# A change to a kernel

A Trainium2 kernel in Tile for eight cores. Each change is traced through the code before it is run; then its result is given, and at the end why.

## The reference

~~~python
import numpy as np
import jax
import jax.numpy as jnp
def _softmax(x, axis=-1):
    return jax.nn.softmax(x, axis=axis)
def _gelu(x):
    return jax.nn.gelu(x, approximate=True)
def _silu(x):
    return jax.nn.silu(x)
def _sigmoid(x):
    return jax.nn.sigmoid(x)
def _layernorm(x, axis=-1, eps=1e-05):
    m = jnp.mean(x, axis=axis, keepdims=True)
    v = jnp.var(x, axis=axis, keepdims=True)
    return (x - m) / jnp.sqrt(v + eps)
def _scatter_add(tgt, idx, src, axis=0):
    return tgt.at[idx].add(src)
def _segment_sum(src, seg, n):
    return jax.ops.segment_sum(src, seg, n)
kernel_name = 'mk_adaln_d1_jaxref_r4_e0b12a'
def setup_float32(seed: int=0):
    np.random.seed(seed)
    _w = jnp.asarray
    def _L0_attn_setup():
        import jax, jax.numpy as jnp
        import numpy as np
        key = jax.random.key(0)
        k1, k2, k3 = jax.random.split(key, 3)
        N, S, D = (8, 512, 256)
        x = jax.random.normal(k1, (N, S, D), dtype=jnp.float32)
        std = np.sqrt(2.0 / D).astype(np.float32)
        w_lhs = jax.random.normal(k2, (1, 1, D), dtype=jnp.float32) * std
        w_rhs = jax.random.normal(k3, (1, 1, D), dtype=jnp.float32) * std
        return {'x': x, 'w_lhs': w_lhs, 'w_rhs': w_rhs}
    _L0_attn_in = _L0_attn_setup()
    def _L0_ffn_setup():
        import jax, jax.numpy as jnp
        import numpy as np
        HIDDEN = 256
        INTER = 1024
        key = jax.random.key(0)
        k1, k2, k3, k4, k5 = jax.random.split(key, 5)
        hidden_states = jax.random.normal(k1, (4, 512, HIDDEN), dtype=jnp.float32)
        W1 = jax.random.normal(k2, (HIDDEN, INTER), dtype=jnp.float32) * (1.0 / np.sqrt(HIDDEN))
        b1 = jax.random.normal(k3, (INTER,), dtype=jnp.float32) * 0.02
        W2 = jax.random.normal(k4, (INTER, HIDDEN), dtype=jnp.float32) * (1.0 / np.sqrt(INTER))
        b2 = jax.random.normal(k5, (HIDDEN,), dtype=jnp.float32) * 0.02
        return {'hidden_states': hidden_states, 'W1': W1, 'b1': b1, 'W2': W2, 'b2': b2}
    _L0_ffn_in = _L0_ffn_setup()
    _L0_c = _w((lambda *s: np.random.randn(*s).astype(np.float32) * 0.05)(8, 256))
    _L0_wmod = _w((lambda *s: np.random.randn(*s).astype(np.float32) * 0.05)(256, 6 * 256) * 256 ** (-0.5))
    _d = {'L0_attn_x': _L0_attn_in['x'], 'L0_attn_w_lhs': _L0_attn_in['w_lhs'], 'L0_attn_w_rhs': _L0_attn_in['w_rhs'], 'L0_ffn_W1': _L0_ffn_in['W1'], 'L0_ffn_b1': _L0_ffn_in['b1'], 'L0_ffn_W2': _L0_ffn_in['W2'], 'L0_ffn_b2': _L0_ffn_in['b2'], 'L0_c': _L0_c, 'L0_wmod': _L0_wmod}
    _x0 = _d['L0_attn_x']
    _d['L0_attn_x'] = jax.random.normal(jax.random.fold_in(jax.random.key(0), 1), (8, 1024, 256), dtype=_x0.dtype)
    del _x0
    return _d
def reference_float32(L0_attn_x, L0_attn_w_lhs, L0_attn_w_rhs, L0_ffn_W1, L0_ffn_b1, L0_ffn_W2, L0_ffn_b2, L0_c, L0_wmod):
    def _L0_attn_ref(x, w_lhs, w_rhs):
        import jax, jax.numpy as jnp
        import numpy as np
        lhs = x * w_lhs
        rhs = x * w_rhs
        scores = jnp.einsum('nsd,ntd->nst', lhs, rhs)
        attn = jax.nn.softmax(scores, axis=2)
        return jnp.einsum('nst,ntd->nsd', attn, x)
    def _L0_ffn_ref(hidden_states, W1, b1, W2, b2):
        import jax, jax.numpy as jnp
        import numpy as np
        HIDDEN = 256
        INTER = 1024
        h = jax.nn.relu(jnp.einsum('bsh,hi->bsi', hidden_states, W1) + b1)
        return jnp.einsum('bsi,ih->bsh', h, W2) + b2
    x = L0_attn_x
    mod = (_silu(L0_c) @ L0_wmod).reshape(L0_c.shape[0], 6, 1, -1)
    sa, ca, ga, sb, cb, gb = (mod[:, 0], mod[:, 1], mod[:, 2], mod[:, 3], mod[:, 4], mod[:, 5])
    ga = (2 * (ga >= 0) - 1) * jnp.maximum(jnp.abs(ga), 0.25)
    gb = (2 * (gb >= 0) - 1) * jnp.maximum(jnp.abs(gb), 0.25)
    h = _layernorm(x, axis=-1) * (1 + ca) + sa
    x = x + ga * _L0_attn_ref(h, L0_attn_w_lhs, L0_attn_w_rhs)
    h = _layernorm(x, axis=-1) * (1 + cb) + sb
    x = x + gb * _L0_ffn_ref(h, L0_ffn_W1, L0_ffn_b1, L0_ffn_W2, L0_ffn_b2)
    return x
_drawn_inputs = setup_float32
def setup_float32(seed=0):
    import zlib
    import numpy as np
    out = dict(_drawn_inputs(seed))
    spreads = {}
    factors = {'L0_attn_w_lhs': 8.0, 'L0_attn_w_rhs': 8.0, 'L0_ffn_b1': 8.0, 'L0_ffn_b2': 8.0}
    for name, (base, spread) in spreads.items():
        noise = np.random.default_rng([zlib.crc32(name.encode()), seed]).standard_normal(out[name].shape)
        drawn = base * np.exp(spread * noise) if base else spread * noise
        out[name] = jnp.asarray(drawn.astype(out[name].dtype))
    for name, factor in factors.items():
        out[name] = (out[name] * factor).astype(out[name].dtype)
    return out
def setup_inputs():
    return {k: jnp.asarray(v).astype(jnp.bfloat16) for k, v in setup_float32(0).items()}
def reference(**inputs):
    out = reference_float32(**{k: v.astype(jnp.float32) for k, v in inputs.items()})
    return jax.tree.map(lambda v: v.astype(jnp.bfloat16), out)
~~~

## The kernel

This version passes the check below.

~~~python
from concourse import bass, mybir
from concourse.libnrt import PhysicalAddress, logical_to_physical_core_id, get_dma_mask_from_physical
from concourse.masks import make_identity
ET = mybir.EngineType
ALU = mybir.AluOpType
ACT = mybir.ActivationFunctionType
AX = mybir.AxisListType
BF = mybir.dt.bfloat16
F32 = mybir.dt.float32
def input_shard_spec():
    return {"L0_attn_x": (("core_a", "core_b", "hbm"), None, None),
            "L0_c": (("core_a", "core_b", "hbm"), None)}
def gather_to_rank0(tc, cc, srcs, slots, ov):
    nc = tc.nc
    for arm in tc.SwitchCoreId(engines=[ET.Pool, ET.SP], n=256):
        base = arm.logical - arm.logical % 8
        r = arm.logical % 8
        node = arm.pa.node_id
        root = PhysicalAddress.from_phys(logical_to_physical_core_id(base, node), node)
        if r == 0:
            cc.wait_entry_barrier(synchronizes=[])
            total = 0
            for q in range(1, 8):
                total += bin(get_dma_mask_from_physical(logical_to_physical_core_id(base + q, node), root.phys)).count("1")
            for j in range(len(srcs)):
                if j < len(srcs) - 1:
                    nc.sync.dma_start(out=ov[:, 0, j, :], in_=srcs[j][:])
                if j == len(srcs) - 2:
                    nc.sync.dma_start(out=ov[:, 0, j + 1, :], in_=srcs[j + 1][:])
                cc.wait_inc(cc.sems[j], total, acquire=[slots[j][:]])
                nc.sync.dma_start(out=ov[:, 1:8, j, :], in_=slots[j][:, 1:8, :])
        else:
            mask = get_dma_mask_from_physical(arm.pa.phys, root.phys)
            for j in range(len(srcs)):
                cc.remote_dma(slots[j][:, r, :], srcs[j][:], remote_sem=cc.sems[j],
                              pid=root.pnc, routing_id=root.rid, dma_engine_mask=mask)
def kernel(tc, ins, outs):
    nc = tc.nc
    x, out = ins["L0_attn_x"], outs[0]
    NB = 8
    TOP, SHIFT, VSCALE = 84.0, 78.0, 2.0 ** -10
    ov = out[:, :, :].rearrange("r (p j) d -> p r j d", j=NB)
    xv = x[0, :, :].rearrange("(p j) d -> p j d", j=NB)
    with tc.sbuf_pool(name="const", bufs=1) as cp, \
            tc.sbuf_pool(name="work", bufs=2) as wp, \
            tc.psum_pool(name="psV", bufs=2) as psV, \
            tc.psum_pool(name="psT", bufs=2) as psT:
        psS_scope = tc.psum_pool(name="psS", bufs=2)
        psS = psS_scope.__enter__()
        slots = [cp.tile([128, 8, 256], BF, name=f"ev{j}") for j in range(NB)]
        res = [cp.tile([128, 256], BF, name=f"res{j}") for j in range(NB)]
        with tc.collective(replica_groups=[list(range(8))], shared_outs=[e[:] for e in slots], sems=NB) as cc:
            with tc.manual_schedule(engines={ET.PE, ET.Activation, ET.DVE, ET.Pool, ET.SP}):
                cT = cp.tile([128, 2], BF, name="cT")
                wlr = cp.tile([128, 2, 2], BF, name="wlr")
                nc.scalar.dma_start(out=cT[:], in_=ins["L0_c"][0, :].rearrange("(k p) -> p k", p=128))
                nc.scalar.preload_act_table_set("natural_log_exp_and_others")
                xa = cp.tile([128, 8, 256], BF, name="xa")
                wm = [cp.tile([128, 2, 512], BF, name=f"wm{h}") for h in range(3)]
                wmv = ins["L0_wmod"][:, :].rearrange("(k p) n -> p k n", p=128)
                w1 = cp.tile([128, 2, 1024], BF, name="w1")
                w2 = cp.tile([128, 8, 256], BF, name="w2")
                b1 = cp.tile([128, 8], BF, name="b1")
                b2 = cp.tile([128, 2], BF, name="b2")
                nc.sync.dma_start(out=xa[:, 0:2, :], in_=xv[:, 0:2, :])
                nc.sync.dma_start(out=xa[:, 2:4, :], in_=xv[:, 2:4, :])
                nc.sync.dma_start(out=wlr[:, 0, :], in_=ins["L0_attn_w_lhs"][0, 0, :].rearrange("(k p) -> p k", p=128))
                nc.sync.dma_start(out=wlr[:, 1, :], in_=ins["L0_attn_w_rhs"][0, 0, :].rearrange("(k p) -> p k", p=128))
                nc.sync.dma_start(out=wm[0][:], in_=wmv[:, :, 0:512])
                nc.sync.dma_start(out=wm[1][:], in_=wmv[:, :, 512:1024])
                nc.sync.dma_start(out=wm[2][:], in_=wmv[:, :, 1024:1536])
                nc.sync.dma_start(out=xa[:, 4:8, :], in_=xv[:, 4:8, :])
                nc.sync.dma_start(out=b2[:], in_=ins["L0_ffn_b2"][:].rearrange("(k p) -> p k", p=128))
                nc.sync.dma_start(out=w2[:], in_=ins["L0_ffn_W2"][:, :].rearrange("(k p) n -> p k n", p=128))
                nc.sync.dma_start(out=w1[:], in_=ins["L0_ffn_W1"][:, :].rearrange("(k p) n -> p k n", p=128))
                nc.sync.dma_start(out=b1[:], in_=ins["L0_ffn_b1"][:].rearrange("(k p) -> p k", p=128))
                zero = cp.tile([128, 512], BF, name="zero")
                nc.vector.memset(zero[:], 0.0)
                ident = cp.tile([128, 128], BF, name="ident")
                make_identity(nc, ident[:])
                eps = cp.tile([128, 1], F32, name="eps")
                nc.vector.memset(eps[:], 1e-5)
                one = cp.tile([128, 1], F32, name="one")
                nc.vector.memset(one[:], 1.0)
                ones = cp.tile([128, 128], BF, name="ones")
                nc.gpsimd.memset(ones[:], 1.0)
                vv = cp.tile([128, NB, 257], BF, name="vv")
                nc.gpsimd.memset(vv[:, :, 256:257], VSCALE)
                pw = psS.tile([128, 2, 512], F32, name="pw", tag="a")
                for n in range(11):
                    nc.tensor.matmul(pw[:, 0, :], lhsT=zero[:, 0:128], rhs=zero[:], start=True, stop=True)
                st = cp.tile([128, 8, 6], F32, name="st")
                mv = cp.tile([128, 8, 2], F32, name="mv")
                rs = cp.tile([128, 8], F32, name="rs")
                xn = [cp.tile([128, 256], BF, name=f"xn{i}") for i in range(NB)]
                def stats(*blocks):
                    for i in blocks:
                        nc.vector.bn_stats(out=st[:, i, :], in_=xa[:, i, :])
                    for i in blocks:
                        nc.vector.bn_aggr(out=mv[:, i, :], in_=st[:, i, :])
                def normalise(i):
                    nc.vector.tensor_scalar(out=xn[i][:], in0=xa[:, i, :], scalar1=mv[:, i, 0:1],
                                            scalar2=rs[:, i:i + 1], op0=ALU.subtract, op1=ALU.mult)
                def rstd(a, b):
                    nc.scalar.activation(out=rs[:, a:b], in_=mv[:, a:b, 1], func=ACT.Ln, bias=eps[:])
                    nc.scalar.activation(out=rs[:, a:b], in_=rs[:, a:b], func=ACT.Exp, scale=-0.5)
                u = cp.tile([128, 2], F32, name="u")
                ua = cp.tile([128, 2], F32, name="ua")
                sgn = cp.tile([128, 2], F32, name="sgn")
                th = cp.tile([128, 2], F32, name="th")
                sc = cp.tile([128, 2], BF, name="sc")
                nc.gpsimd.tensor_scalar(out=th[:], in0=cT[:], scalar1=-80.0, scalar2=None, op0=ALU.max)
                nc.scalar.activation(out=th[:], in_=th[:], func=ACT.Exp, scale=-1.0)
                nc.scalar.activation(out=th[:], in_=th[:], func=ACT.Ln, bias=one[:])
                nc.scalar.activation(out=th[:], in_=th[:], func=ACT.Exp, scale=-1.0)
                nc.gpsimd.tensor_tensor(out=u[:], in0=wlr[:, 0, :], in1=wlr[:, 1, :], op=ALU.mult)
                nc.gpsimd.tensor_scalar(out=sgn[:], in0=u[:], scalar1=0.0, scalar2=2.0, op0=ALU.is_ge, op1=ALU.mult)
                nc.gpsimd.tensor_tensor(out=sc[:], in0=th[:], in1=cT[:], op=ALU.mult)
                nc.gpsimd.tensor_scalar(out=sgn[:], in0=sgn[:], scalar1=1.0, scalar2=None, op0=ALU.subtract)
                nc.gpsimd.tensor_tensor(out=ua[:], in0=u[:], in1=sgn[:], op=ALU.mult)
                nc.gpsimd.tensor_scalar(out=ua[:], in0=ua[:], scalar1=1e-37, scalar2=None, op0=ALU.max)
                mod = cp.tile([128, 6, 2], F32, name="mod")
                def columns(name, *parts):
                    pm = psV.tile([128, 4 * len(parts)], F32, name=name, tag="v")
                    for q, h in enumerate(parts):
                        for col in range(4):
                            c = 4 * q + col
                            for k in range(2):
                                nc.tensor.matmul(pm[:, c:c + 1], lhsT=wm[h][:, k, col * 128:(col + 1) * 128],
                                                 rhs=sc[:, k:k + 1], start=(k == 0), stop=(k == 1))
                    return pm
                stats(0, 1)
                rstd(0, 2)
                stats(2, 3)
                rstd(2, 4)
                nc.scalar.activation(out=ua[:], in_=ua[:], func=ACT.Ln)
                nc.scalar.activation(out=ua[:], in_=ua[:], func=ACT.Exp, scale=0.5)
                pm = columns("pm0", 0)
                normalise(0)
                normalise(1)
                normalise(2)
                normalise(3)
                ab = cp.tile([128, 2, 2], F32, name="ab")
                nc.vector.tensor_tensor(out=ab[:, 0, :], in0=pm[:, 0:2], in1=ua[:], op=ALU.mult)
                nc.vector.scalar_tensor_tensor(out=ab[:, 1, :], in0=pm[:, 2:4], scalar=1.0, in1=ua[:], op0=ALU.add, op1=ALU.mult)
                nc.vector.tensor_copy(out=mod[:, 0:2, :].rearrange("p a b -> p (a b)"), in_=pm[:])
                aT = [cp.tile([128, 2, 512], BF, name=f"aT{h}") for h in range(2)]
                bT = cp.tile([128, 2, 1024], BF, name="bT")
                sq = [cp.tile([128, 2, 512], BF, name=f"sq{h}") for h in range(2)]
                nb = [cp.tile([128, 1], F32, name=f"nb{h}") for h in range(2)]
                def transposes(h):
                    pts = [psT.tile([128, 512], BF, name=f"ptx{h}{k}", tag="t") for k in range(2)]
                    for j in range(4):
                        for k in range(2):
                            nc.tensor.transpose(pts[k][:, j * 128:(j + 1) * 128], xn[h * 4 + j][:, k * 128:(k + 1) * 128], ident[:])
                    return pts
                def fill_a(h, k, pts, engine):
                    if engine == "A":
                        nc.scalar.activation(out=aT[h][:, k, :], in_=pts[k][:], func=ACT.Identity, bias=ab[:, 0, k:k + 1], scale=ab[:, 1, k:k + 1])
                    else:
                        nc.vector.tensor_scalar(out=aT[h][:, k, :], in0=pts[k][:], scalar1=ab[:, 1, k:k + 1], scalar2=ab[:, 0, k:k + 1],
                                                op0=ALU.mult, op1=ALU.add)
                def fill_b(h, k):
                    nc.vector.tensor_scalar(out=bT[:, k, h * 512:(h + 1) * 512], in0=aT[h][:, k, :], scalar1=sgn[:, k:k + 1], scalar2=None, op0=ALU.mult)
                def norms(h):
                    pn = psV.tile([128, 512], F32, name=f"pn{h}", tag="v")
                    for k in range(2):
                        nc.tensor.matmul(pn[:], lhsT=ones[:], rhs=sq[h][:, k, :], start=(k == 0), stop=(k == 1))
                    return pn
                def largest(h, pn):
                    nc.vector.tensor_reduce(out=nb[h][:], in_=pn[:], axis=AX.X, op=ALU.max, negate=True)
                P = cp.tile([128, NB, 1024], BF, name="P")
                def pair_scores(i, n):
                    ps = psS.tile([128, 2, 512], F32, name=f"S{i}{n}", tag="a")
                    for k in (1, 0):
                        for q in range(2):
                            nc.tensor.matmul(ps[:, q, :], lhsT=bT[:, k, (i + q) * 128:(i + q + 1) * 128], rhs=aT[n][:, k, :],
                                             start=(k == 1), stop=(k == 0))
                    return ps
                def pair_exponent(i, n, ps, shift):
                    nc.scalar.activation(out=P[:, i:i + 2, n * 512:(n + 1) * 512], in_=ps[:], func=ACT.Exp, bias=shift[:], scale=1.0)
                pts = transposes(0)
                pm = columns("pm12", 1, 2)
                fill_a(0, 0, pts, "A")
                fill_a(0, 1, pts, "D")
                fill_b(0, 1)
                fill_b(0, 0)
                nc.gpsimd.tensor_tensor(out=sq[0][:, 1, :], in0=aT[0][:, 1, :], in1=aT[0][:, 1, :], op=ALU.mult)
                nc.scalar.activation(out=sq[0][:, 0, :], in_=aT[0][:, 0, :], func=ACT.Square)
                s00 = pair_scores(0, 0)
                junk = cp.tile([128, 256], F32, name="junk")
                nm7 = cp.tile([128, 1], F32, name="nm7")
                nc.scalar.activation(out=junk[:], in_=xa[:, 7, :], func=ACT.Copy, scale=-1.0 / 4096, accum_out=nm7[:])
                nc.scalar.activation(out=junk[:], in_=xa[:, 7, :], func=ACT.Square, scale=1.0 / 16, bias=nm7[:], accum_out=mv[:, 7, 1:2])
                stats(4, 5, 6)
                nc.vector.tensor_copy(out=mod[:, 2:6, :].rearrange("p a b -> p (a b)"), in_=pm[:])
                pn = norms(0)
                s20 = pair_scores(2, 0)
                nc.gpsimd.tensor_scalar(out=mv[:, 7, 0:1], in0=nm7[:], scalar1=-16.0, scalar2=None, op0=ALU.mult)
                rstd(4, 8)
                largest(0, pn)
                nC0 = cp.tile([128, 1], F32, name="nC0")
                for i in range(4, 8):
                    normalise(i)
                gt = cp.tile([128, 2, 2], F32, name="gt")
                sg_ = cp.tile([128, 2, 2], F32, name="sg_")
                g_ = mod[:, 2:6:3, :]
                nc.gpsimd.tensor_scalar(out=sg_[:], in0=g_, scalar1=0.0, scalar2=2.0, op0=ALU.is_ge, op1=ALU.mult)
                nc.gpsimd.tensor_scalar(out=sg_[:], in0=sg_[:], scalar1=1.0, scalar2=None, op0=ALU.subtract)
                nc.gpsimd.tensor_tensor(out=gt[:], in0=sg_[:], in1=g_, op=ALU.mult)
                nc.gpsimd.tensor_scalar(out=gt[:], in0=gt[:], scalar1=0.25, scalar2=None, op0=ALU.max)
                nc.gpsimd.tensor_scalar(out=nC0[:], in0=nb[0][:], scalar1=TOP, scalar2=-SHIFT, op0=ALU.add, op1=ALU.min)
                pair_exponent(0, 0, s00, nC0)
                nc.gpsimd.tensor_scalar(out=mod[:, 1:5:3, :], in0=mod[:, 1:5:3, :], scalar1=1.0, scalar2=None, op0=ALU.add)
                nc.gpsimd.tensor_tensor(out=gt[:], in0=gt[:], in1=sg_[:], op=ALU.mult)
                cols = cp.tile([128, 4, 2], BF, name="cols")
                g1 = cp.tile([128, 2], F32, name="g1")
                nc.gpsimd.tensor_tensor(out=g1[:], in0=mod[:, 1, :], in1=gt[:, 0, :], op=ALU.mult)
                nc.gpsimd.tensor_tensor(out=cols[:, 1, :], in0=mod[:, 0, :], in1=gt[:, 0, :], op=ALU.mult)
                nc.gpsimd.tensor_scalar(out=cols[:, 0, :], in0=g1[:], scalar1=VSCALE, scalar2=None, op0=ALU.mult)
                nc.gpsimd.tensor_copy(out=cols[:, 2, :], in_=gt[:, 1, :])
                nc.gpsimd.tensor_tensor(out=cols[:, 3, :], in0=b2[:], in1=gt[:, 1, :], op=ALU.mult)
                sp = [cp.tile([128, 2, 256], BF, name=f"sp{h}") for h in range(2)]
                def spread(h):
                    pg = psV.tile([128, 2, 2, 128], F32, name=f"pg{h}", tag="v")
                    for v in range(2):
                        for k in range(2):
                            nc.tensor.matmul(pg[:, v, k, :], lhsT=cols[:, 2 * h + v, k:k + 1].to_broadcast([128, 128]), rhs=ident[:], start=True, stop=True)
                    return pg
                def keep(h, pg):
                    nc.scalar.activation(out=sp[h][:].rearrange("p a b -> p (a b)"), in_=pg[:].rearrange("p a b c -> p (a b c)"), func=ACT.Copy)
                def values(*blocks):
                    for i in blocks:
                        nc.vector.tensor_tensor(out=vv[:, i, 0:256], in0=xn[i][:], in1=sp[0][:, 0, :], op=ALU.mult)
                pts = transposes(1)
                pg0 = spread(0)
                pg1 = spread(1)
                fill_a(1, 0, pts, "A")
                fill_a(1, 1, pts, "D")
                keep(0, pg0)
                for k in (1, 0):
                    nc.vector.tensor_tensor(out=sq[1][:, k, :], in0=aT[1][:, k, :], in1=aT[1][:, k, :], op=ALU.mult)
                pair_exponent(2, 0, s20, nC0)
                s01 = pair_scores(0, 1)
                pn = norms(1)
                s21 = pair_scores(2, 1)
                values(0, 1, 2)
                largest(1, pn)
                nC1 = cp.tile([128, 1], F32, name="nC1")
                okC = cp.tile([128, 1], F32, name="okC")
                nc.vector.tensor_scalar(out=nC1[:], in0=nb[1][:], scalar1=TOP, scalar2=nC0[:], op0=ALU.add, op1=ALU.min)
                keep(1, pg1)
                pair_exponent(0, 1, s01, nC1)
                pair_exponent(2, 1, s21, nC1)
                values(3)
                fill_b(1, 1)
                fill_b(1, 0)
                nc.vector.tensor_tensor(out=okC[:], in0=nC1[:], in1=nC0[:], op=ALU.is_equal)
                xg = cp.tile([128, NB * 256], F32, name="xg")
                def row256(t, i):
                    return t[:, i * 256:(i + 1) * 256]
                for i in range(NB):
                    nc.gpsimd.tensor_tensor(out=row256(xg, i), in0=xa[:, i, :], in1=sp[0][:, 1, :], op=ALU.add)
                values(4, 5, 6, 7)
                w2g = cp.tile([128, 8, 256], BF, name="w2g")
                for k in range(8):
                    nc.vector.tensor_tensor(out=w2g[:, k, :], in0=w2[:, k, :], in1=sp[1][:, 0, :], op=ALU.mult)
                po = [None] * NB
                def attend(i, pool, tag, part=range(8)):
                    if part[0] == 0:
                        po[i] = pool.tile([128, 257], F32, name=f"po{i}", tag=tag)
                    for t in part:
                        nc.tensor.matmul(po[i][:], lhsT=P[:, t, i * 128:(i + 1) * 128], rhs=vv[:, t, :], start=(t == 0), stop=(t == 7))
                def mirrored(t):
                    pm_ = psV.tile([128, 2, 512], BF, name=f"mr{t}", tag="v")
                    for q in range(2):
                        for i in range(4):
                            nc.tensor.transpose(pm_[:, q, i * 128:(i + 1) * 128], P[:, i, (t + q) * 128:(t + q + 1) * 128], ident[:])
                    return pm_
                attend(0, psT, "t", range(0, 4))
                attend(1, psT, "t", range(0, 4))
                pair_exponent(4, 1, pair_scores(4, 1), nC1)
                m4, m6 = mirrored(4), mirrored(6)
                nc.vector.tensor_copy(out=P[:, 4:6, 0:512], in_=m4[:])
                nc.scalar.activation(out=P[:, 6:8, 0:512], in_=m6[:], func=ACT.Copy)
                pair_exponent(6, 1, pair_scores(6, 1), nC1)
                attend(0, psT, "t", range(4, 8))
                attend(1, psT, "t", range(4, 8))
                attend(2, psV, "v")
                attend(3, psV, "v")
                psS_scope.__exit__(None, None, None)
                psA_scope = tc.psum_pool(name="psA", bufs=4)
                psA = psA_scope.__enter__()
                x2T = cp.tile([128, 2, 1024], BF, name="x2T")
                x1 = cp.tile([128, NB * 256], F32, name="x1")
                xb = cp.tile([128, NB * 256], F32, name="xb")
                x2 = [cp.tile([128, 256], BF, name=f"x2{i}") for i in range(NB)]
                s2 = [cp.tile([128, 6], F32, name=f"s2{i}") for i in range(NB)]
                lc = cp.tile([128, NB], F32, name="lc")
                rl = cp.tile([128, NB], F32, name="rl")
                m2 = cp.tile([128, NB, 2], F32, name="m2")
                r2 = cp.tile([128, NB], F32, name="r2")
                nmr = cp.tile([128, NB], F32, name="nmr")
                def sums(g):
                    pair = (2 * g, 2 * g + 1)
                    for i in pair:
                        nc.vector.tensor_scalar(out=lc[:, i:i + 1], in0=po[i][:, 256:257], scalar1=1e-37, scalar2=None, op0=ALU.max)
                    nc.vector.reciprocal(out=rl[:, pair[0]:pair[1] + 1], in_=lc[:, pair[0]:pair[1] + 1])
                def residual(i):
                    nc.vector.scalar_tensor_tensor(out=row256(x1, i), in0=po[i][:, 0:256], scalar=rl[:, i:i + 1], in1=row256(xg, i),
                                                   op0=ALU.mult, op1=ALU.add)
                    nc.gpsimd.tensor_tensor(out=row256(xb, i), in0=row256(x1, i), in1=sp[1][:, 1, :], op=ALU.add)
                def spreads(*blocks):
                    for i in blocks:
                        nc.vector.bn_stats(out=s2[i][:], in_=row256(x1, i))
                    for i in blocks:
                        nc.vector.bn_aggr(out=m2[:, i, :], in_=s2[i][:])
                def scales(g):
                    sl = slice(2 * g, 2 * g + 2)
                    nc.scalar.activation(out=r2[:, sl], in_=m2[:, sl, 1], func=ACT.Ln, bias=eps[:])
                    nc.scalar.activation(out=r2[:, sl], in_=r2[:, sl], func=ACT.Exp, scale=-0.5)
                def centre(g):
                    for i in (2 * g, 2 * g + 1):
                        nc.vector.tensor_scalar(out=x2[i][:], in0=row256(x1, i), scalar1=m2[:, i, 0:1], scalar2=r2[:, i:i + 1],
                                                op0=ALU.subtract, op1=ALU.mult)
                def centre_act(g):
                    sl = slice(2 * g, 2 * g + 2)
                    nc.gpsimd.tensor_tensor(out=nmr[:, sl], in0=m2[:, sl, 0], in1=r2[:, sl], op=ALU.mult)
                    nc.gpsimd.tensor_scalar(out=nmr[:, sl], in0=nmr[:, sl], scalar1=-1.0, scalar2=None, op0=ALU.mult)
                    for i in (2 * g, 2 * g + 1):
                        nc.scalar.activation(out=x2[i][:], in_=row256(x1, i), func=ACT.Identity, bias=nmr[:, i:i + 1], scale=r2[:, i:i + 1])
                def turn(g):
                    p2 = psT.tile([128, 2, 256], BF, name=f"p2{g}", tag="t")
                    for k in range(2):
                        for q in range(2):
                            nc.tensor.transpose(p2[:, k, q * 128:(q + 1) * 128], x2[2 * g + q][:, k * 128:(k + 1) * 128], ident[:])
                    for k in range(2):
                        nc.scalar.activation(out=x2T[:, k, g * 256:(g + 1) * 256], in_=p2[:, k, :], func=ACT.Identity,
                                             bias=mod[:, 3, k:k + 1], scale=mod[:, 4, k:k + 1])
                hs = [cp.tile([128, 8, 256], BF, name=f"hs{g}") for g in range(4)]
                def ffn1(g, chunks, engines):
                    for n, e in zip(chunks, engines):
                        ph = psA.tile([128, 256], F32, name=f"ph{g}{n}", tag="a")
                        for k in range(2):
                            nc.tensor.matmul(ph[:], lhsT=w1[:, k, n * 128:(n + 1) * 128], rhs=x2T[:, k, g * 256:(g + 1) * 256], start=(k == 0), stop=(k == 1))
                        if e == "A":
                            nc.scalar.activation(out=hs[g][:, n, :], in_=ph[:], func=ACT.Relu, bias=b1[:, n:n + 1], scale=1.0)
                        else:
                            nc.vector.tensor_scalar(out=hs[g][:, n, :], in0=ph[:], scalar1=b1[:, n:n + 1], scalar2=0.0, op0=ALU.add, op1=ALU.max)
                def ffn2_into(i, pf):
                    g, q = i // 2, i % 2
                    for n in range(8):
                        nc.tensor.matmul(pf[:], lhsT=hs[g][:, n, q * 128:(q + 1) * 128], rhs=w2g[:, n, :], start=(n == 0), stop=(n == 7))
                def finish(i, pf):
                    nc.vector.tensor_tensor(out=res[i][:], in0=pf[:], in1=row256(xb, i), op=ALU.add)
                def ffn2(i):
                    pf = psV.tile([128, 256], F32, name=f"pf{i}", tag="v")
                    ffn2_into(i, pf)
                    finish(i, pf)
                okb = cp.tile([128, NB], BF, name="okb")
                col1 = cp.tile([128, 1], BF, name="col1")
                nc.gpsimd.memset(col1[:], 1.0)
                count = cp.tile([1, 1], mybir.dt.int32, name="count")
                def in_range():
                    nc.vector.tensor_scalar(out=okb[:], in0=lc[:], scalar1=1e-32 * VSCALE, scalar2=okC[:], op0=ALU.is_ge, op1=ALU.mult)
                def tally():
                    pk = psT.tile([1, NB], F32, name="pk", tag="t")
                    nc.tensor.matmul(pk[:], lhsT=col1[:], rhs=okb[:], start=True, stop=True)
                    return pk
                def report(pk):
                    with nc.allow_low_precision(reason="a count of at most 1024"):
                        nc.vector.tensor_reduce(out=count[:], in_=pk[:], axis=AX.X, op=ALU.add)
                def true_max():
                    with tc.For_i(0, NB) as i:
                        c128, c256 = bass.ds(i * 128, 128), bass.ds(i * 256, 256)
                        Pr = wp.tile([128, 1024], BF, name="Pr")
                        nm = wp.tile([128, 2], F32, name="nm")
                        ps = []
                        for n in range(2):
                            p_ = psA.tile([128, 512], F32, name=f"M{n}", tag="a")
                            for k in range(2):
                                nc.tensor.matmul(p_[:], lhsT=bT[:, k, c128], rhs=aT[n][:, k, :], start=(k == 0), stop=(k == 1))
                            nc.vector.tensor_reduce(out=nm[:, n:n + 1], in_=p_[:], axis=AX.X, op=ALU.max, negate=True)
                            ps.append(p_)
                        nc.vector.tensor_tensor(out=nm[:, 0:1], in0=nm[:, 0:1], in1=nm[:, 1:2], op=ALU.min)
                        for n in range(2):
                            nc.scalar.activation(out=Pr[:, n * 512:(n + 1) * 512], in_=ps[n][:], func=ACT.Exp, bias=nm[:, 0:1], scale=1.0)
                        pt = psT.tile([128, NB, 128], BF, name="Mt", tag="t")
                        for t in range(NB):
                            nc.tensor.transpose(pt[:, t, :], Pr[:, t * 128:(t + 1) * 128], ident[:])
                        PT = wp.tile([128, NB, 128], BF, name="PT")
                        nc.vector.tensor_copy(out=PT[:], in_=pt[:])
                        pq = psA.tile([128, 257], F32, name="pq", tag="a")
                        for t in range(NB):
                            nc.tensor.matmul(pq[:], lhsT=PT[:, t, :], rhs=vv[:, t, :], start=(t == 0), stop=(t == 7))
                        rq = wp.tile([128, 1], F32, name="rq")
                        nc.vector.reciprocal(out=rq[:], in_=pq[:, 256:257])
                        xq = wp.tile([128, 256], F32, name="xq")
                        nc.vector.scalar_tensor_tensor(out=xq[:], in0=pq[:, 0:256], scalar=rq[:], in1=xg[:, c256], op0=ALU.mult, op1=ALU.add)
                        sq = wp.tile([128, 6], F32, name="sq")
                        nc.vector.bn_stats(out=sq[:], in_=xq[:])
                        mq = wp.tile([128, 2], F32, name="mq")
                        nc.vector.bn_aggr(out=mq[:], in_=sq[:])
                        rr = wp.tile([128, 1], F32, name="rr")
                        nc.scalar.activation(out=rr[:], in_=mq[:, 1:2], func=ACT.Ln, bias=eps[:])
                        nc.scalar.activation(out=rr[:], in_=rr[:], func=ACT.Exp, scale=-0.5)
                        yq = wp.tile([128, 256], BF, name="yq")
                        nc.vector.tensor_scalar(out=yq[:], in0=xq[:], scalar1=mq[:, 0:1], scalar2=rr[:], op0=ALU.subtract, op1=ALU.mult)
                        nc.vector.tensor_tensor(out=xb[:, c256], in0=xq[:], in1=sp[1][:, 1, :], op=ALU.add)
                        nc.vector.tensor_copy(out=x1[:, c256], in_=xq[:])
                        nc.vector.tensor_copy(out=m2[:, bass.ds(i, 1), :].rearrange("p a b -> p (a b)"), in_=mq[:])
                        nc.vector.tensor_copy(out=r2[:, bass.ds(i, 1)], in_=rr[:])
                        pz = psT.tile([128, 2, 128], BF, name="pz", tag="t")
                        for k in range(2):
                            nc.tensor.transpose(pz[:, k, :], yq[:, k * 128:(k + 1) * 128], ident[:])
                        for k in range(2):
                            nc.scalar.activation(out=x2T[:, k, c128], in_=pz[:, k, :], func=ACT.Identity,
                                                 bias=mod[:, 3, k:k + 1], scale=mod[:, 4, k:k + 1])
                sums(0)
                residual(0)
                residual(1)
                spreads(0, 1)
                scales(0)
                centre_act(0)
                attend(4, psA, "a")
                attend(5, psA, "a")
                sums(1)
                residual(2)
                residual(3)
                spreads(2, 3)
                scales(1)
                attend(6, psV, "v")
                turn(0)
                sums(2)
                residual(4)
                residual(5)
                centre(1)
                attend(7, psV, "v")
                ffn1(0, range(0, 3), "AAA")
                sums(3)
                in_range()
                pk = tally()
                residual(6)
                report(pk)
                ffn1(0, range(3, 7), "DADA")
                residual(7)
                ffn1(0, range(7, 8), "D")
                turn(1)
                spreads(4, 5)
                spreads(6, 7)
                pf01 = [psV.tile([128, 256], F32, name=f"pf{i}", tag="v") for i in range(2)]
                for i in range(2):
                    ffn2_into(i, pf01[i])
                good = nc.values_load(count[0:1, 0:1], min_val=0, max_val=1024)
                with tc.If(good < 1024):
                    true_max()
                    ffn1(0, range(8), "ADADADAD")
                    for i in range(2):
                        ffn2_into(i, pf01[i])
                scales(2)
                finish(0, pf01[0])
                ffn1(1, range(8), "ADADADAD")
                scales(3)
                centre(2)
                finish(1, pf01[1])
                centre(3)
                ffn2(2)
                turn(2)
                ffn2(3)
                turn(3)
                ffn1(2, range(8), "DDADADAD")
                ffn2(4)
                ffn2(5)
                ffn1(3, range(8), "ADADADAD")
                ffn2(6)
                for half, (pool, tag) in enumerate(((psV, "v"), (psT, "t"))):
                    cs = slice(half * 128, half * 128 + 128)
                    pf = pool.tile([128, 128], F32, name=f"pf7{half}", tag=tag)
                    for n in range(8):
                        nc.tensor.matmul(pf[:], lhsT=hs[3][:, n, 128:256], rhs=w2g[:, n, cs], start=(n == 0), stop=(n == 7))
                    nc.vector.tensor_tensor(out=res[7][:, cs], in0=pf[:], in1=row256(xb, 7)[:, cs], op=ALU.add)
            psA_scope.__exit__(None, None, None)
            gather_to_rank0(tc, cc, res, slots, ov)
~~~

## The check

Each version is built for the chip and then run in the instruction-level simulator with its race detector on. The run must end, and the outputs must be finite and agree with the reference within bounds. A version can fail by a data race, a semaphore race, a deadlock, NaN or inf, wrong values, a read of memory that it has not written, or a refusal by the build. The simulator fills memory that was never written with NaN and refuses most reads of bytes that still belong to an earlier tile. Tile gives a tile its slot at its first write; tiles of one tag take their slots in the order in which the code first writes them, while other ready work may be reordered; a deadlock over slots is found when the kernel is built.

## Change 1, to the kernel above

~~~diff
--- before.py
+++ after.py
@@ -68,8 +68,8 @@
                 nc.sync.dma_start(out=wlr[:, 1, :], in_=ins["L0_attn_w_rhs"][0, 0, :].rearrange("(k p) -> p k", p=128))
                 nc.sync.dma_start(out=wm[0][:], in_=wmv[:, :, 0:512])
                 nc.sync.dma_start(out=wm[1][:], in_=wmv[:, :, 512:1024])
+                nc.sync.dma_start(out=xa[:, 4:8, :], in_=xv[:, 4:8, :])
                 nc.sync.dma_start(out=wm[2][:], in_=wmv[:, :, 1024:1536])
-                nc.sync.dma_start(out=xa[:, 4:8, :], in_=xv[:, 4:8, :])
                 nc.sync.dma_start(out=b2[:], in_=ins["L0_ffn_b2"][:].rearrange("(k p) -> p k", p=128))
                 nc.sync.dma_start(out=w2[:], in_=ins["L0_ffn_W2"][:, :].rearrange("(k p) n -> p k n", p=128))
                 nc.sync.dma_start(out=w1[:], in_=ins["L0_ffn_W1"][:, :].rearrange("(k p) n -> p k n", p=128))
@@ -87,7 +87,7 @@
                 vv = cp.tile([128, NB, 257], BF, name="vv")
                 nc.gpsimd.memset(vv[:, :, 256:257], VSCALE)
                 pw = psS.tile([128, 2, 512], F32, name="pw", tag="a")
-                for n in range(11):
+                for n in range(9):
                     nc.tensor.matmul(pw[:, 0, :], lhsT=zero[:, 0:128], rhs=zero[:], start=True, stop=True)
                 st = cp.tile([128, 8, 6], F32, name="st")
                 mv = cp.tile([128, 8, 2], F32, name="mv")
@@ -120,22 +120,28 @@
                 nc.gpsimd.tensor_tensor(out=ua[:], in0=u[:], in1=sgn[:], op=ALU.mult)
                 nc.gpsimd.tensor_scalar(out=ua[:], in0=ua[:], scalar1=1e-37, scalar2=None, op0=ALU.max)
                 mod = cp.tile([128, 6, 2], F32, name="mod")
-                def columns(name, *parts):
-                    pm = psV.tile([128, 4 * len(parts)], F32, name=name, tag="v")
-                    for q, h in enumerate(parts):
-                        for col in range(4):
-                            c = 4 * q + col
-                            for k in range(2):
-                                nc.tensor.matmul(pm[:, c:c + 1], lhsT=wm[h][:, k, col * 128:(col + 1) * 128],
-                                                 rhs=sc[:, k:k + 1], start=(k == 0), stop=(k == 1))
-                    return pm
+                def columns(pm, c0, h):
+                    for col in range(4):
+                        for k in range(2):
+                            nc.tensor.matmul(pm[:, c0 + col:c0 + col + 1], lhsT=wm[h][:, k, col * 128:(col + 1) * 128],
+                                             rhs=sc[:, k:k + 1], start=(k == 0), stop=(k == 1))
                 stats(0, 1)
                 rstd(0, 2)
                 stats(2, 3)
                 rstd(2, 4)
                 nc.scalar.activation(out=ua[:], in_=ua[:], func=ACT.Ln)
                 nc.scalar.activation(out=ua[:], in_=ua[:], func=ACT.Exp, scale=0.5)
-                pm = columns("pm0", 0)
+                pts = [None, None]
+                def transposes(h, *blocks):
+                    if blocks[0] == 0:
+                        pts[:] = [psT.tile([128, 512], BF, name=f"ptx{h}{k}", tag="t") for k in range(2)]
+                    for j in blocks:
+                        for k in range(2):
+                            nc.tensor.transpose(pts[k][:, j * 128:(j + 1) * 128], xn[h * 4 + j][:, k * 128:(k + 1) * 128], ident[:])
+                pm = psV.tile([128, 4], F32, name="pm0", tag="v")
+                transposes(0, 0, 1)
+                columns(pm, 0, 0)
+                transposes(0, 2, 3)
                 normalise(0)
                 normalise(1)
                 normalise(2)
@@ -148,12 +154,6 @@
                 bT = cp.tile([128, 2, 1024], BF, name="bT")
                 sq = [cp.tile([128, 2, 512], BF, name=f"sq{h}") for h in range(2)]
                 nb = [cp.tile([128, 1], F32, name=f"nb{h}") for h in range(2)]
-                def transposes(h):
-                    pts = [psT.tile([128, 512], BF, name=f"ptx{h}{k}", tag="t") for k in range(2)]
-                    for j in range(4):
-                        for k in range(2):
-                            nc.tensor.transpose(pts[k][:, j * 128:(j + 1) * 128], xn[h * 4 + j][:, k * 128:(k + 1) * 128], ident[:])
-                    return pts
                 def fill_a(h, k, pts, engine):
                     if engine == "A":
                         nc.scalar.activation(out=aT[h][:, k, :], in_=pts[k][:], func=ACT.Identity, bias=ab[:, 0, k:k + 1], scale=ab[:, 1, k:k + 1])
@@ -164,8 +164,9 @@
                     nc.vector.tensor_scalar(out=bT[:, k, h * 512:(h + 1) * 512], in0=aT[h][:, k, :], scalar1=sgn[:, k:k + 1], scalar2=None, op0=ALU.mult)
                 def norms(h):
                     pn = psV.tile([128, 512], F32, name=f"pn{h}", tag="v")
-                    for k in range(2):
-                        nc.tensor.matmul(pn[:], lhsT=ones[:], rhs=sq[h][:, k, :], start=(k == 0), stop=(k == 1))
+                    parts = 2 - h
+                    for k in range(parts):
+                        nc.tensor.matmul(pn[:], lhsT=ones[:], rhs=sq[h][:, k, :], start=(k == 0), stop=(k == parts - 1))
                     return pn
                 def largest(h, pn):
                     nc.vector.tensor_reduce(out=nb[h][:], in_=pn[:], axis=AX.X, op=ALU.max, negate=True)
@@ -179,8 +180,8 @@
                     return ps
                 def pair_exponent(i, n, ps, shift):
                     nc.scalar.activation(out=P[:, i:i + 2, n * 512:(n + 1) * 512], in_=ps[:], func=ACT.Exp, bias=shift[:], scale=1.0)
-                pts = transposes(0)
-                pm = columns("pm12", 1, 2)
+                pm12 = psV.tile([128, 8], F32, name="pm12", tag="v")
+                columns(pm12, 0, 1)
                 fill_a(0, 0, pts, "A")
                 fill_a(0, 1, pts, "D")
                 fill_b(0, 1)
@@ -188,12 +189,17 @@
                 nc.gpsimd.tensor_tensor(out=sq[0][:, 1, :], in0=aT[0][:, 1, :], in1=aT[0][:, 1, :], op=ALU.mult)
                 nc.scalar.activation(out=sq[0][:, 0, :], in_=aT[0][:, 0, :], func=ACT.Square)
                 s00 = pair_scores(0, 0)
+                columns(pm12, 4, 2)
                 junk = cp.tile([128, 256], F32, name="junk")
                 nm7 = cp.tile([128, 1], F32, name="nm7")
                 nc.scalar.activation(out=junk[:], in_=xa[:, 7, :], func=ACT.Copy, scale=-1.0 / 4096, accum_out=nm7[:])
                 nc.scalar.activation(out=junk[:], in_=xa[:, 7, :], func=ACT.Square, scale=1.0 / 16, bias=nm7[:], accum_out=mv[:, 7, 1:2])
-                stats(4, 5, 6)
-                nc.vector.tensor_copy(out=mod[:, 2:6, :].rearrange("p a b -> p (a b)"), in_=pm[:])
+                for i in (4, 5, 6):
+                    nc.vector.bn_stats(out=st[:, i, :], in_=xa[:, i, :])
+                    if i == 5:
+                        nc.vector.tensor_copy(out=mod[:, 2:6, :].rearrange("p a b -> p (a b)"), in_=pm12[:])
+                for i in (4, 5, 6):
+                    nc.vector.bn_aggr(out=mv[:, i, :], in_=st[:, i, :])
                 pn = norms(0)
                 s20 = pair_scores(2, 0)
                 nc.gpsimd.tensor_scalar(out=mv[:, 7, 0:1], in0=nm7[:], scalar1=-16.0, scalar2=None, op0=ALU.mult)
@@ -207,9 +213,9 @@
                 g_ = mod[:, 2:6:3, :]
                 nc.gpsimd.tensor_scalar(out=sg_[:], in0=g_, scalar1=0.0, scalar2=2.0, op0=ALU.is_ge, op1=ALU.mult)
                 nc.gpsimd.tensor_scalar(out=sg_[:], in0=sg_[:], scalar1=1.0, scalar2=None, op0=ALU.subtract)
+                nc.gpsimd.tensor_scalar(out=nC0[:], in0=nb[0][:], scalar1=TOP, scalar2=-SHIFT, op0=ALU.add, op1=ALU.min)
                 nc.gpsimd.tensor_tensor(out=gt[:], in0=sg_[:], in1=g_, op=ALU.mult)
                 nc.gpsimd.tensor_scalar(out=gt[:], in0=gt[:], scalar1=0.25, scalar2=None, op0=ALU.max)
-                nc.gpsimd.tensor_scalar(out=nC0[:], in0=nb[0][:], scalar1=TOP, scalar2=-SHIFT, op0=ALU.add, op1=ALU.min)
                 pair_exponent(0, 0, s00, nC0)
                 nc.gpsimd.tensor_scalar(out=mod[:, 1:5:3, :], in0=mod[:, 1:5:3, :], scalar1=1.0, scalar2=None, op0=ALU.add)
                 nc.gpsimd.tensor_tensor(out=gt[:], in0=gt[:], in1=sg_[:], op=ALU.mult)
@@ -221,8 +227,8 @@
                 nc.gpsimd.tensor_copy(out=cols[:, 2, :], in_=gt[:, 1, :])
                 nc.gpsimd.tensor_tensor(out=cols[:, 3, :], in0=b2[:], in1=gt[:, 1, :], op=ALU.mult)
                 sp = [cp.tile([128, 2, 256], BF, name=f"sp{h}") for h in range(2)]
-                def spread(h):
-                    pg = psV.tile([128, 2, 2, 128], F32, name=f"pg{h}", tag="v")
+                def spread(h, pool, tag):
+                    pg = pool.tile([128, 2, 2, 128], F32, name=f"pg{h}", tag=tag)
                     for v in range(2):
                         for k in range(2):
                             nc.tensor.matmul(pg[:, v, k, :], lhsT=cols[:, 2 * h + v, k:k + 1].to_broadcast([128, 128]), rhs=ident[:], start=True, stop=True)
@@ -232,14 +238,15 @@
                 def values(*blocks):
                     for i in blocks:
                         nc.vector.tensor_tensor(out=vv[:, i, 0:256], in0=xn[i][:], in1=sp[0][:, 0, :], op=ALU.mult)
-                pts = transposes(1)
-                pg0 = spread(0)
-                pg1 = spread(1)
+                transposes(1, 0, 1, 2, 3)
+                pg0 = spread(0, psV, "v")
+                pg1 = spread(1, psV, "v")
                 fill_a(1, 0, pts, "A")
                 fill_a(1, 1, pts, "D")
                 keep(0, pg0)
                 for k in (1, 0):
                     nc.vector.tensor_tensor(out=sq[1][:, k, :], in0=aT[1][:, k, :], in1=aT[1][:, k, :], op=ALU.mult)
+                nc.vector.tensor_tensor(out=sq[1][:, 0, :], in0=sq[1][:, 0, :], in1=sq[1][:, 1, :], op=ALU.add)
                 pair_exponent(2, 0, s20, nC0)
                 s01 = pair_scores(0, 1)
                 pn = norms(1)
@@ -347,9 +354,9 @@
                             nc.scalar.activation(out=hs[g][:, n, :], in_=ph[:], func=ACT.Relu, bias=b1[:, n:n + 1], scale=1.0)
                         else:
                             nc.vector.tensor_scalar(out=hs[g][:, n, :], in0=ph[:], scalar1=b1[:, n:n + 1], scalar2=0.0, op0=ALU.add, op1=ALU.max)
-                def ffn2_into(i, pf):
+                def ffn2_into(i, pf, part=range(8)):
                     g, q = i // 2, i % 2
-                    for n in range(8):
+                    for n in part:
                         nc.tensor.matmul(pf[:], lhsT=hs[g][:, n, q * 128:(q + 1) * 128], rhs=w2g[:, n, :], start=(n == 0), stop=(n == 7))
                 def finish(i, pf):
                     nc.vector.tensor_tensor(out=res[i][:], in0=pf[:], in1=row256(xb, i), op=ALU.add)
@@ -447,7 +454,6 @@
                 ffn1(0, range(7, 8), "D")
                 turn(1)
                 spreads(4, 5)
-                spreads(6, 7)
                 pf01 = [psV.tile([128, 256], F32, name=f"pf{i}", tag="v") for i in range(2)]
                 for i in range(2):
                     ffn2_into(i, pf01[i])
@@ -460,16 +466,21 @@
                 scales(2)
                 finish(0, pf01[0])
                 ffn1(1, range(8), "ADADADAD")
-                scales(3)
                 centre(2)
                 finish(1, pf01[1])
+                spreads(6, 7)
+                ffn2(2)
+                pf3 = psV.tile([128, 256], F32, name="pf3", tag="v")
+                ffn2_into(3, pf3, range(0, 3))
+                turn(2)
+                scales(3)
+                ffn2_into(3, pf3, range(3, 8))
+                finish(3, pf3)
+                ffn1(2, range(0, 4), "DADA")
                 centre(3)
-                ffn2(2)
-                turn(2)
-                ffn2(3)
+                ffn1(2, range(4, 8), "ADAD")
+                ffn2(4)
                 turn(3)
-                ffn1(2, range(8), "DDADADAD")
-                ffn2(4)
                 ffn2(5)
                 ffn1(3, range(8), "ADADADAD")
                 ffn2(6)
~~~

### Trace

1. The diff, hunk by hunk.
 - The loads of `xa[:, 4:8, :]` and `wm[2]` swap places on the SP queue.
 - The warm-up loop into `pw[:, 0, :]` goes from 11 matmuls to 9.
 - `columns` now takes `pm, c0, h` and fills four columns of a tile made by the caller (psV, tag "v"). `pts` becomes a two-entry list. `transposes(h, *blocks)` makes its two psT tiles when `blocks[0] == 0`. Calls `transposes(0, 0, 1)`, `columns(pm, 0, 0)`, `transposes(0, 2, 3)` are put before `normalise(0)`.
 - The old `transposes` and its later call `pts = transposes(0)` go away.
 - `norms(h)` uses `parts = 2 - h`.
 - `pm12` [128, 8] F32 is filled in two calls, with `s00` between them.
 - `stats(4, 5, 6)` is opened up with the copy of `pm12` inside.
 - The `nC0` instruction moves up two places on Pool.
 - `spread` gets pool and tag; `transposes(1, 0, 1, 2, 3)` replaces the old call.
 - A DVE add folds `sq[1][:, 1, :]` into `sq[1][:, 0, :]`.
 - `ffn2_into` gets `part`; the tail reorders `spreads(6, 7)`, `scales(3)`, `ffn2(2)`, `pf3`, `turn(2)`, `centre(3)`, `turn(3)`, and changes the engine string of `ffn1(2)`.

2. Loads and warm-up. `xa[:, 4:8, :]` is first read by the ACT `Copy` of `xa[:, 7, :]` and by the `bn_stats` of blocks 4 to 6, both traced well after the load. `wm[2]` is first read by `columns(pm12, 4, 2)`, also later. The result of `pw` is read nowhere, so 9 matmuls serve as well as 11. Closed.

3. The new `columns`. For h = 0, c0 = 0 the targets are `pm[:, 0:1]` to `pm[:, 3:4]`, each with k = 0 (`start`) and then k = 1 (`stop`). For `pm12` the first call writes columns 0 to 3 and the second, with c0 = 4, columns 4 to 7. Could the `start` of column 4 spoil column 3? The Trainium skill's PSUM page states that a starting matmul clears the written-bits over the bank and leaves the data, and column 3's group has already stopped. The operands `wm[h]` and `sc` are written earlier in the code. Closed.

4. The moved transposes. The relevant lines, in the order in which they are traced, are now:
 `xn = [cp.tile([128, 256], BF, name=f"xn{i}") for i in range(NB)]`
 then `transposes(0, 0, 1)`, `columns(pm, 0, 0)`, `transposes(0, 2, 3)`,
 then `normalise(0)`, `normalise(1)`, `normalise(2)`, `normalise(3)`.
 The first trip of `transposes(0, 0, 1)` has h = 0, j = 0, k = 0: `nc.tensor.transpose(pts[0][:, 0:128], xn[0][:, 0:128], ident[:])`. k = 1 reads `xn[0][:, 128:256]`; j = 1 reads both halves of `xn[1]`. The second call reads `xn[2]` and `xn[3]`.
 Who writes `xn[0]` before that? The only writer of any `xn[i]` is `nc.vector.tensor_scalar(out=xn[i][:], ...)` in `normalise`. Between the creation of the tiles and `transposes(0, 0, 1)` the DVE calls are `stats(0, 1)` and `stats(2, 3)`, which write `st` and `mv`; the ACT calls write `rs`, `th` and `ua`. The definition of `normalise` writes nothing until it is called. No `normalise` call precedes the transposes.

5. Could a dependency still put the transposes behind `normalise`? The tile framework tracks read-after-write from accesses already traced when an instruction is recorded. When the transpose of `xn[0]` is recorded there is no earlier write, so it receives no wait on DVE. When `normalise(0)` is recorded afterwards, it is a write following a read, and the edge runs from the transpose to `normalise`. That makes the order the wrong way round on every schedule: PE reads `xn[0]` first and DVE writes it after. `manual_schedule` names PE and DVE, and nothing printed around it reverses the direction of an edge.
 In the earlier version the same read stood in `pts = transposes(0)`, after all four `normalise` calls, so it had its producer.

6. What the read meets. `xn[0]` has its own name in `const` with `bufs=1`, and a slot is given at its first write. At the transpose there has been no write. The read therefore reaches a tile that has no written bytes, whether it is caught on the tile itself or as unwritten SBUF holding NaN. Nothing else is known to have filled those bytes. This is followed to failure: a read before the first write, on four tiles.

7. Would it be a deadlock? A cycle would need the transpose to wait for `normalise(0)`, and step 5 finds no such wait. No cycle follows from the printed lines.

8. psT and psV slots. `pts` for h = 0 takes both "t" slots; `fill_a(0, ...)` reads them before `transposes(1, 0, 1, 2, 3)` makes the next two, with `blocks[0] == 0`. The "v" order is `pm0`, `pm12`, `pn0`, `pg0`, `pg1`, `pn1`. `pm0` is read by the three DVE lines after `normalise(3)`, before `pn0` needs its slot; `pm12` is read by the copy at i == 5, before `pg0`. Closed.

9. The norms. For h = 1, `parts` = 1 and the only matmul has k = 0 with `start` and `stop` both true. It reads `sq[1][:, 0, :]`, which the new add has filled with both halves' sum before `norms(1)`. The operands are bf16 SBUF on DVE, read and written at equal addresses. The rounding only shifts the exponent's bound `nC1`, with `TOP` as margin. Closed.

10. The `nC0` move. It reads `nb[0]`, written by `largest(0, pn)`, which is traced before it, and `pair_exponent(0, 0, s00, nC0)` stays after. `spread(0, psV, "v")` and `spread(1, psV, "v")` keep the pool and tag of before. Closed.

11. The tail. `spreads(6, 7)` now comes after the `If`, reading `row256(x1, 6)` and `row256(x1, 7)` from `residual`, or from `true_max` if that ran. `scales(3)` follows it and `centre(3)` follows that; `turn(3)` reads `x2[6]`, `x2[7]` last. `turn(2)` follows `centre(2)`. `pf3` runs n = 0 to 2 with `start` at 0, then n = 3 to 7 with `stop` at 7; `turn(2)` between them writes a psT tile, which is another bank. `ffn1(2, range(0, 4), "DADA")` and `range(4, 8)` cover all eight chunks after `turn(2)`. Closed.

12. Weighing. Every reordering but one keeps writers in front of readers. The exception is certain on every schedule: the eight transposes of `xn[0]` to `xn[3]` stand before `normalise(0)` to `normalise(3)`, their only writers. It is met early, ahead of any exponent or output, so NaN in an output or wrong values would only be later consequences. The forecast is a read of memory that was never written.

Verdict before the run: it reads memory that it has not written, or goes out of bounds (chance of passing: 3 in 100).

### Result

The version produced NaN or inf.

~~~text
concourse.bass_interp.WorkerFailure: Worker process crashed during simulation: 1 (exit code 1), 2 (exit code 1), 3 (exit code 1), 4 (exit code 1), 5 (exit code 1), 6 (exit code 1), 7 (exit code 1), 8 (exit code 1)
Worker 1 raised bass_rust.NonfiniteError: ptx01_222 has 65536 nan elements, 100%
(The other workers' errors are in this exception's `raised`, and on stderr.)
~~~

## Trying a fix

Step 4 of the trace found this fault. The message's `ptx01` is the tile for h = 0, k = 1; its 65536 NaN elements, 100%, are 128 x 512, all four blocks transposed before `normalise`. The four calls must be traced before their transposes.

~~~diff
--- before.py
+++ after.py
@@ -139,12 +139,12 @@
                         for k in range(2):
                             nc.tensor.transpose(pts[k][:, j * 128:(j + 1) * 128], xn[h * 4 + j][:, k * 128:(k + 1) * 128], ident[:])
+                normalise(0)
+                normalise(1)
+                normalise(2)
+                normalise(3)
                 pm = psV.tile([128, 4], F32, name="pm0", tag="v")
                 transposes(0, 0, 1)
                 columns(pm, 0, 0)
                 transposes(0, 2, 3)
-                normalise(0)
-                normalise(1)
-                normalise(2)
-                normalise(3)
                 ab = cp.tile([128, 2, 2], F32, name="ab")
                 nc.vector.tensor_tensor(out=ab[:, 0, :], in0=pm[:, 0:2], in1=ua[:], op=ALU.mult)
~~~

Each `xn[0]` to `xn[3]` now has its DVE writer recorded before PE reads it, while the split transposes stay around `columns`. The `normalise` calls need only `xa`, `mv` and `rs`, all written earlier, so PE and DVE form no cycle, and no tile is added. What the early NaN may have hidden is the rounded norm sum, the split `pm12` or the reordered tail; each keeps its writers first, so a pass is likely. Chance of passing: 93 in 100.

The patched version passed the check.

The pass confirms that the missing order between `normalise` and the transposes was the fault; the patched version was not run on a chip. The patch cures it: each transpose now follows its own `xn[i]`'s writer, and PE keeps `columns(pm, 0, 0)` between the two transpose calls, so the change gives up none of its parts. The rounded norm sum and the reordered tail passed only as part of the whole; neither was tested alone.

## Why change 1 failed

The code order decides the case: a read recorded before any write has no producer to wait for, and the later write is ordered behind the read. In the kernel before the change, `pts = transposes(0)` stood after all four `normalise` calls, and that placement protected the read.

On a chip the same program would also transpose whatever bytes lay in `xn`'s memory, since the normalised values are written only afterwards, and the scores would be built from them. So the code shows real harm; a chip run is not run.

The trace in hindsight. The forecast of a failure and its cause were right, but not the kind reported: the verdict and step 12 named a read of unwritten memory, and the run reported NaN. Steps 4 and 5 decided the cause, and they hold. The result settles the question that step 6 left open: the read was not refused; it ran and carried the NaN fill into the transposed tile. It also bears out step 7, as the simulation ran and no deadlock was reported. The trace named no second fault, and the other reorderings that it closed remain in the patched version, which passed.

To carry over. When calls that read a tile are moved up, or calls that write it are moved down, check that the write whose value is wanted still stands above the read in the code; a helper's definition writes nothing, and a read is not made to wait for a write traced later.
